# Rescheduling the node LayerNorm, the raw-gather batches and the accumulator clearing into the first LAG steps of the chunk pipeline

A Trainium2 kernel in raw Bass, reviewed for correctness before it was run.

## The reference

~~~python
import numpy as np
import jax
import jax.numpy as jnp
def _softmax(x, axis=-1):
    return jax.nn.softmax(x, axis=axis)
def _gelu(x):
    return jax.nn.gelu(x, approximate=True)
def _silu(x):
    return jax.nn.silu(x)
def _sigmoid(x):
    return jax.nn.sigmoid(x)
def _layernorm(x, axis=-1, eps=1e-05):
    m = jnp.mean(x, axis=axis, keepdims=True)
    v = jnp.var(x, axis=axis, keepdims=True)
    return (x - m) / jnp.sqrt(v + eps)
def _scatter_add(tgt, idx, src, axis=0):
    return tgt.at[idx].add(src)
def _segment_sum(src, seg, n):
    return jax.ops.segment_sum(src, seg, n)
kernel_name = 'mk_gnn_preln_d1_gnn_r8_b88e6f'
def setup_inputs(seed: int=0):
    np.random.seed(seed)
    _w = jnp.asarray
    def _rec_inputs():
        import jax
        import jax.numpy as jnp
        _gk = jax.random.key(seed)
        x = -0.0005121 + 1.001 * jax.random.normal(jax.random.fold_in(_gk, 1), (12500, 64), jnp.float32)
        _s = jax.random.randint(jax.random.fold_in(_gk, 2), (100000,), 0, 12500, jnp.int32)
        _d = jax.random.randint(jax.random.fold_in(_gk, 3), (100000,), 0, 12500, jnp.int32)
        _loop = jnp.arange(12500, dtype=jnp.int32)
        src = jnp.concatenate([_s, _d, _loop])
        dst = jnp.concatenate([_d, _s, _loop])
        _o = jnp.argsort(dst, stable=True)
        src = src[_o]
        dst = dst[_o]
        edge_attr_64 = -9.77346e-05 + 0.999888 * jax.random.normal(jax.random.fold_in(_gk, 12), (212500, 64), jnp.float32)
        return (x, src, dst, edge_attr_64)
    x, src, dst, edge_attr_64 = _rec_inputs()
    def _L0_gnn_setup():
        import jax, jax.numpy as jnp
        import numpy as np
        N_NODES = 6250
        N_EDGES = 100000
        NODE_DIM = 64
        EDGE_DIM = 64
        OUT_DIM = 64
        key = jax.random.key(seed)
        ks = jax.random.split(key, 8)
        y = jax.random.normal(ks[0], (N_NODES, NODE_DIM), jnp.float32)
        edge_x = jax.random.normal(ks[1], (N_EDGES, EDGE_DIM), jnp.float32)
        src = jax.random.randint(ks[2], (N_EDGES,), 0, N_NODES, jnp.int32)
        dst = jax.random.randint(ks[3], (N_EDGES,), 0, N_NODES, jnp.int32)
        d_in = NODE_DIM + EDGE_DIM
        s = 1.0 / np.sqrt(d_in).astype(np.float32)
        W_pre = jax.random.uniform(ks[4], (d_in, d_in), jnp.float32, -s, s)
        b_pre = jax.random.uniform(ks[5], (d_in,), jnp.float32, -s, s)
        W_up = jax.random.uniform(ks[6], (d_in, OUT_DIM), jnp.float32, -s, s)
        b_up = jax.random.uniform(ks[7], (OUT_DIM,), jnp.float32, -s, s)
        return {'y': y, 'edge_x': edge_x, 'src': src, 'dst': dst, 'W_pre': W_pre, 'b_pre': b_pre, 'W_up': W_up, 'b_up': b_up}
    _L0_gnn_all = _L0_gnn_setup()
    _L0_gnn_in = {k: v for k, v in _L0_gnn_all.items() if k in ('W_pre', 'b_pre', 'W_up', 'b_up')}
    del _L0_gnn_all
    return {'x': x, 'src': src, 'dst': dst, 'edge_attr_64': edge_attr_64, 'L0_gnn_W_pre': _L0_gnn_in['W_pre'], 'L0_gnn_b_pre': _L0_gnn_in['b_pre'], 'L0_gnn_W_up': _L0_gnn_in['W_up'], 'L0_gnn_b_up': _L0_gnn_in['b_up']}
def reference(x, src, dst, edge_attr_64, L0_gnn_W_pre, L0_gnn_b_pre, L0_gnn_W_up, L0_gnn_b_up):
    import jax
    import jax.numpy as jnp
    def _L0_gnn_ref(y, edge_x, src, dst, W_pre, b_pre, W_up, b_up):
        import jax, jax.numpy as jnp
        import numpy as np
        N_NODES = 6250
        N_EDGES = 100000
        NODE_DIM = 64
        EDGE_DIM = 64
        OUT_DIM = 64
        msg_in = jnp.concatenate([y[src], edge_x], axis=1)
        msg = jax.nn.relu(msg_in @ W_pre + b_pre)
        num = y.shape[0]
        z_sum = jax.ops.segment_sum(msg, dst, num_segments=num)
        deg = jax.ops.segment_sum(jnp.ones(dst.shape, msg.dtype), dst, num_segments=num)
        z = z_sum / jnp.maximum(deg, 1.0)[:, None]
        h = jax.nn.relu(z @ W_up + b_up) + y
        return jnp.where(deg[:, None] > 0, h, y)
    h = jnp.maximum(_layernorm(x, axis=-1), 0.0)
    x = x + _L0_gnn_ref(h, edge_attr_64, src, dst, L0_gnn_W_pre, L0_gnn_b_pre, L0_gnn_W_up, L0_gnn_b_up)
    return x
_drawn_inputs = setup_inputs
def setup_inputs(seed=0):
    import zlib
    import numpy as np
    out = dict(_drawn_inputs(seed))
    spreads = {}
    factors = {'edge_attr_64': 3.412, 'L0_gnn_b_pre': 7.034}
    for name, (base, spread) in spreads.items():
        noise = np.random.default_rng([zlib.crc32(name.encode()), seed]).standard_normal(out[name].shape)
        drawn = base * np.exp(spread * noise) if base else spread * noise
        out[name] = jnp.asarray(drawn.astype(out[name].dtype))
    for name, factor in factors.items():
        out[name] = (out[name] * factor).astype(out[name].dtype)
    return out
~~~

## The kernel before

This version passed the check below.

Parts that the change does not touch are left out, as marked.

~~~python
import concourse.bass as bass
from concourse import mybir
from contextlib import ExitStack
def gnn_kernel(nc, x, src, dst, edge, W_pre, b_pre, W_up, b_up, out):
    f32, bf16, i32 = mybir.dt.float32, mybir.dt.bfloat16, mybir.dt.int32
    ALU, ACT, AX = mybir.AluOpType, mybir.ActivationFunctionType, mybir.AxisListType
    N, D = x.shape
    E, DE = edge.shape
    F = D + DE
    P = 128
    EPS = 1e-5
    J = 4
    CHUNK = J * P
    CHUNKS = E // CHUNK
    U = 5
    STEPS = CHUNKS // U
    TAIL0 = CHUNKS * CHUNK
    TAIL = E - TAIL0
    WIN = 64
    assert STEPS * U == CHUNKS and STEPS <= P and 0 < TAIL <= P and F == P
    NP = 125
    NK = N // NP
    PIECES = 4
    KA = 13
    KP = NK // PIECES
    RAW = 2
    BATCHES = [(0, 3), (3, 6), (6, 8), (8, 10)]
    assert BATCHES[-1][1] == RAW * U
    assert NP * NK == N and PIECES * KP == NK
    GE = 125
    GT = E // GE
    GN = 500
    GB = -(-N // GN)
    assert GE * GT == E
    ACCW = max(GB * GN, N + WIN)
    FP = 75
    FIN = 2 * FP
    LAG = 3
    LOOP_FIN = STEPS - LAG
    HEAD = 1280
    ZEROINGS = (LAG - 1) * U
    ZW = -(-(ACCW - HEAD) // ZEROINGS)
    EXTRA = (N - LOOP_FIN * FIN) // (2 * NP)
    G_FIN = N // (2 * NP)
    assert LOOP_FIN * FIN + EXTRA * 2 * NP == N and G_FIN * 2 * NP == N
    C = D + 1
    src_steps = src[0:TAIL0].rearrange("(i e) -> i e", i=STEPS)
    dst_steps = dst[0:TAIL0].rearrange("(i e) -> i e", i=STEPS)
    edge_chunks = edge[0:TAIL0, :].rearrange("(c p j) f -> c p j f", p=P, j=J)
    x_nodes = x.rearrange("(p k) f -> p k f", k=NK)
    h_table = nc.dram_tensor("h_table", [N, D], f32)
    h_table_nodes = h_table.rearrange("(p k) f -> p k f", k=NK)
    with ExitStack() as ctx:
        def sb(name, shape, dt=f32):
            return ctx.enter_context(nc.sbuf_tensor(name, shape, dt))
        def sem(name):
            return ctx.enter_context(nc.semaphore(name))
# ... lines 58 to 76 left out
        EROWS = RAW * U * J
# ... lines 78 to 80 left out
        h_nodes = sb("h_nodes", [NP, NK, D])
        base_f = sb("base_f", [STEPS, U])
        acc = sb("acc", [P, 2, ACCW])
        IDX = U * CHUNK
        src_f, dst_f = acc[0:STEPS, 0, HEAD:HEAD + IDX], acc[0:STEPS, 0, HEAD + IDX:HEAD + 2 * IDX]
        first_src = sb("first_src", [P, U, J], i32)
        src_cols = sb("src_cols", [P, STEPS + 1, U, J], i32)
        rel_cols = sb("rel_cols", [P, STEPS, U, J])
        base_row = sb("base_row", [1, CHUNKS + 1], i32)
        base_ok = sb("base_ok", [1, CHUNKS + 1], i32)
        base_min = sb("base_min", [1, STEPS], i32)
        misplaced = sb("misplaced", [1, CHUNKS + 1])
        n_misplaced = sb("n_misplaced", [1, 2])
        assert (CHUNKS + 1) % 2 == 0
        ext = sb("ext", [P, 2])
        outside = sb("outside", [P, 2])
        n_outside_f = sb("n_outside_f", [1, 1])
        n_outside = sb("n_outside", [1, 1], i32)
        comb = [sb(f"comb{u}", [P, J, F]) for u in range(U)]
        src_idx = [sb(f"src_idx{u}", [P, J], i32) for u in range(U)]
        onehot = [sb(f"onehot{u}", [P, J, WIN]) for u in range(U)]
        SLOT = [0, 1, 0, 1, 2]
        assert len(SLOT) == U
        comb_t = [sb(f"comb_t{b}", [F, J, P]) for b in range(3)]
        msg = [sb(f"msg{b}", [P, J, F]) for b in range(3)]
# ... lines 106 to 113 left out
        g_dst = sb("g_dst", [GE, 1], i32)
        g_src = sb("g_src", [GE, 1], i32)
        g_dst_f = sb("g_dst_f", [GE, 1])
        g_onehot = comb[1][0:GE, :, :].rearrange("p j f -> p (j f)")[:, 0:GN]
# ... lines 118 to 120 left out
        x_part, h_part, xh, upd, res = rows[0:5]
        assert EXTRA == 2
        more_sums = [sums, x_area[:, 4 * NP:8 * NP].rearrange("q (c s p) -> q c s p", c=2, s=2)]
        more_x, more_h, more_xh, more_res = (rows[5 + q * EXTRA:5 + (q + 1) * EXTRA] for q in range(4))
        deg_max = sb("deg_max", [NP, 2])
        deg_inv = sb("deg_inv", [NP, 2])
        bank = [ctx.enter_context(nc.psum_tensor(f"bank{i}", [P, 512], f32)) for i in range(8)]
# ... lines 128 to 133 left out
        more_ps = [bank[7], bank[1]]
        src_banks, dst_banks = bank[0:4], bank[4:8]
        x_in = [sem(f"x_in{g}") for g in range(PIECES)]
        first_src_in = sem("first_src_in")
        src_in, dst_in, base_in, tail_in, bias_in, weights_in = (
            sem("src_in"), sem("dst_in"), sem("base_in"), sem("tail_in"), sem("bias_in"), sem("weights_in"))
        consts_made, pool_prep, v_prep = sem("consts_made"), sem("pool_prep"), sem("v_prep")
        src_float, dst_rel = sem("src_float"), sem("dst_rel")
        src_turned, rel_turned = sem("src_turned"), sem("rel_turned")
        src_cols_done, rel_cols_done = sem("src_cols_done"), sem("rel_cols_done")
        var_done, std_done, scale_done = sem("var_done"), sem("std_done"), sem("scale_done")
        iota_wide = sem("iota_wide")
        h_by_act, h_by_dve, h_stored = sem("h_by_act"), sem("h_by_dve"), sem("h_stored")
        e_var_done, e_std_done, e_diff_done, e_ready = (
            sem("e_var_done"), sem("e_std_done"), sem("e_diff_done"), sem("e_ready"))
        acc_zero = sem("acc_zero")
        b_wide_made, bias_multiplied, bias_made = sem("b_wide_made"), sem("bias_multiplied"), sem("bias_made")
        out_cols, counted, flag_ready = sem("out_cols"), sem("counted"), sem("flag_ready")
# ... lines 152 to 164 left out
        g_acc_done = sem("g_acc_done")
        DONE = CHUNKS + 1
        FLAG_MAX = 2 * P + 2 * TAIL + CHUNKS + 1
        def nodes_of(tensor, first, p):
            return tensor[bass.ds(first, 2 * p), :].rearrange("(s p) f -> p s f", s=2)
        def after_loop(k):
            return LOOP_FIN * FIN + (k - LOOP_FIN) * 2 * NP
        def node_piece(g):
            return slice(g * KP, (g + 1) * KP)
        block = ctx.enter_context(nc.Block())
        @block.sync
        def _(sp):
            for g in range(PIECES):
                sp.dma_start(x_sb[:, node_piece(g), :], x_nodes[:, node_piece(g), :]).then_inc(x_in[g], 16)
            def load_edges(i, u):
                sp.dma_start(comb[u][:, :, D:F],
                             edge_chunks[bass.ds(i * U + u, 1), :, :, :].rearrange("c p j f -> (c p) j f")
                             ).then_inc(edge_in[u], 16)
            for u in range(U):
                load_edges(0, u)
            with nc.allow_non_contiguous_dma(reason="one index of each chunk"):
                sp.dma_start(base_row[:, 0:CHUNKS],
                             dst[0:TAIL0].rearrange("(a c e) -> a c e", a=1, e=CHUNK)[:, :, 0]).then_inc(base_in, 16)
            sp.dma_start(base_row[:, CHUNKS:CHUNKS + 1], dst[TAIL0:TAIL0 + 1].rearrange("(a b) -> a b", a=1)
                         ).then_inc(base_in, 16)
            sp.dma_start(b_neg[:, :], b_pre.rearrange("(a f) -> a f", a=1).broadcast_to([P, F])).then_inc(bias_in, 16)
            sp.dma_start(w_pre[:, :], W_pre).then_inc(weights_in, 16)
            sp.dma_start(w_up[:, 0:D], W_up).then_inc(weights_in, 16)
            sp.dma_start(b_up_all[:, :], b_up.rearrange("(a f) -> a f", a=1).broadcast_to([P, D])).then_inc(weights_in, 16)
            sp.dma_start(b_col[:, :], b_pre.rearrange("(f a) -> f a", a=1)).then_inc(weights_in, 16)
            sp.dma_start(tail_src[:, :], src[TAIL0:E].rearrange("(p a) -> p a", a=1)).then_inc(tail_in, 16)
            sp.dma_start(tail_dst[:, 0:1], dst[TAIL0:E].rearrange("(p a) -> p a", a=1)).then_inc(tail_in, 16)
            sp.dma_start(tail_dst[:, 1:2], dst[TAIL0:TAIL0 + 1].rearrange("(p a) -> p a", a=1).broadcast_to([TAIL, 1])
                         ).then_inc(tail_in, 16)
            sp.dma_start(tail_comb[:, D:F], edge[TAIL0:E, :]).then_inc(tail_in, 16)
            for g in range(PIECES):
                sp.wait_ge(h_by_act, g + 1)
                sp.wait_ge(h_by_dve, g + 1)
                sp.dma_start(h_table_nodes[:, node_piece(g), :], h_nodes[:, node_piece(g), :]).then_inc(h_stored, 16)
            def load_part(first, p):
                sp.dma_start(x_part[0:p, :, :], nodes_of(x, first, p)).then_inc(part_in, 16)
                sp.dma_start(h_part[0:p, :, :], nodes_of(h_table, first, p)).then_inc(part_in, 16)
            def store_result(k, first, p):
                sp.wait_ge(res_ready, k + 1)
                sp.dma_start(nodes_of(out, first, p), res[0:p, :, :]).then_inc(stored, 16)
            def loop_step(i, store, load):
                for u in range(U):
                    sp.wait_ge(turned, i * U + (u - U + 1))
                    load_edges(i, u)
                    if u == 0 and store:
                        store_result(i - (LAG + 1), (i - (LAG + 1)) * FIN, FP)
                    if u == 2 and load:
                        if store:
                            sp.wait_ge(stored, 16 * (i - LAG))
                        load_part((i - LAG) * FIN, FP)
            with sp.Fori(1, LAG) as i:
                loop_step(i, False, False)
            loop_step(LAG, False, True)
            with sp.Fori(LAG + 1, STEPS) as i:
                loop_step(i, True, True)
            for e in range(EXTRA):
                first = after_loop(LOOP_FIN + e)
                sp.dma_start(more_x[e], nodes_of(x, first, NP)).then_inc(more_in, 16)
                sp.dma_start(more_h[e], nodes_of(h_table, first, NP)).then_inc(more_in, 16)
            last = LOOP_FIN - 1
            store_result(last, last * FIN, FP)
# ... lines 231 to 236 left out
            with sp.If(flag > 0):
                with sp.Fori(0, GT) as t:
                    sp.wait_ge(g_next, t + 1)
                    sp.dma_start(g_dst[:, :], dst[bass.ds(t * GE, GE)].rearrange("(p a) -> p a", a=1)).then_inc(g_in, 16)
                    sp.dma_start(g_src[:, :], src[bass.ds(t * GE, GE)].rearrange("(p a) -> p a", a=1)).then_inc(g_in, 16)
                    sp.dma_start(comb[0][0:GE, 0, D:F], edge[bass.ds(t * GE, GE), :]).then_inc(g_in, 16)
                with sp.Fori(0, G_FIN) as b:
# ... lines 244 to 250 left out
        def _(pool):
            steps = [0]
            def step(ins):
                steps[0] += 1
                ins.then_inc(pool_prep, 1)
                pool.wait_ge(pool_prep, steps[0])
            step(pool.memset(ident[:, :], 0.0))
            pool.affine_select(out=ident[:, :], in_=ident[:, :], compare_op=ALU.not_equal, fill=1.0,
                               base=0, pattern=[[-1, P]], channel_multiplier=1).then_inc(consts_made, 1)
            pool.iota(iota[:, 0:WIN], pattern=[[1, WIN]], base=0, channel_multiplier=0,
                      allow_small_or_imprecise_dtypes=True).then_inc(consts_made, 1)
            pool.iota(base_min[:, :], pattern=[[FIN, STEPS]], base=-(LAG - 1) * FIN, channel_multiplier=0
                      ).then_inc(consts_made, 1)
            def gather(u, table, index):
                pool.sem_inc(gathers_begun, 1)
                for j in range(J):
                    pool.indirect_dma_start(
                        out=comb[u][:, j, 0:D], out_offset=None, in_=table[:, :],
                        in_offset=bass.IndirectOffsetOnAxis(ap=index[:, j:j + 1], axis=0),
                        bounds_check=N - 1).then_inc(h_in[u], 16)
            def gather_step(i, table):
                for u in range(U):
                    pool.wait_ge(src_idx_set, i * U + (u - U + 1))
                    pool.wait_ge(turned, i * U + (u - U + 1))
                    gather(u, table, src_idx[u])
            pool.wait_ge(first_src_in, 16)
            for u in range(U):
                gather(u, x, first_src[:, u, :])
            for i in range(1, RAW):
                gather_step(i, x)
            pool.wait_ge(h_stored, 16 * PIECES)
            with pool.Fori(RAW, STEPS) as i:
                gather_step(i, h_table)
            pool.wait_ge(tail_in, 16 * 4)
            pool.indirect_dma_start(
                out=tail_comb[:, 0:D], out_offset=None, in_=h_table[:, :],
                in_offset=bass.IndirectOffsetOnAxis(ap=tail_src[:, 0:1], axis=0),
                bounds_check=N - 1).then_inc(tail_h_in, 16)
            pool.wait_ge(flag_ready, 1)
            flag = pool.value_load(n_outside[0:1, 0:1], min_val=0, max_val=FLAG_MAX)
            with pool.If(flag > 0):
                pool.iota(iota[:, :], pattern=[[1, GN]], base=0, channel_multiplier=0,
                          allow_small_or_imprecise_dtypes=True).then_inc(iota_wide, 1)
                with pool.Fori(0, GT) as t:
                    pool.wait_ge(g_in, 48 * t + 48)
                    pool.sem_inc(gathers_begun, 1)
                    pool.indirect_dma_start(
                        out=comb[0][0:GE, 0, 0:D], out_offset=None, in_=h_table[:, :],
                        in_offset=bass.IndirectOffsetOnAxis(ap=g_src[:, 0:1], axis=0),
                        bounds_check=N - 1).then_inc(g_h_in, 16)
            with pool.Else():
                pool.nop()
        @block.scalar
        def _(act):
            act.dma_start(first_src[:, :, :], src[0:IDX].rearrange("(u p j) -> p u j", u=U, p=P)).then_inc(first_src_in, 16)
            act.dma_start(src_f.bitcast(i32), src_steps).then_inc(src_in, 16)
            act.dma_start(dst_f.bitcast(i32), dst_steps).then_inc(dst_in, 16)
            act.wait_ge(v_prep, 1)
            act.activation(eps_root[:, :], eps[:, :], ACT.Sqrt)
            def clear(first, past):
                act.activation(acc[:, :, first:past], zeros[:, 0:1].unsqueeze(1).broadcast_to([P, 2, past - first]), ACT.Copy
                               ).then_inc(acc_zero, 1)
            def root(g):
                ks = node_piece(g)
                act.wait_ge(var_done, g + 1)
                act.activation(rstd[:, ks], var[:, ks], ACT.Sqrt, scale=1.0 / D, bias=eps[0:NP, 0:1]).then_inc(std_done, 1)
            def normalize(g):
                act.wait_ge(scale_done, g + 1)
                for k in range(g * KP, g * KP + KA):
                    last = act.activation(h_nodes[:, k, :], x_sb[:, k, :], ACT.Relu,
                                          scale=rstd[:, k:k + 1], bias=shift[:, k:k + 1])
                last.then_inc(h_by_act, 1)
            def batch_root(b):
                rows = slice(BATCHES[b][0] * J, BATCHES[b][1] * J)
                act.wait_ge(e_var_done, b + 1)
                act.activation(e_rstd[:, rows], e_var[:, rows], ACT.Sqrt, scale=1.0 / D, bias=eps[:, 0:1]
                               ).then_inc(e_std_done, 1)
            act.wait_ge(src_in, 16)
            act.activation(src_f, src_f.bitcast(i32), ACT.Copy).then_inc(src_float, 1)
            root(0)
            root(1)
            normalize(0)
            per_bank = U * J // 4
            src_flat = src_cols[:, 0:STEPS, :, :].rearrange("p i u j -> p i (u j)")
            for q in range(4):
                act.wait_ge(src_turned, q + 1)
                act.activation(src_flat[:, :, q * per_bank:(q + 1) * per_bank],
                               src_banks[q][:, 0:per_bank * STEPS].rearrange("p (m i) -> p i m", m=per_bank),
                               ACT.Copy).then_inc(src_cols_done, 1)
            act.wait_ge(src_cols_done, 4 + 1)
            for u in range(U):
                act.activation(src_idx[u][:, :], src_cols[:, 1, u, :], ACT.Copy).then_inc(src_idx_set, 1)
            root(2)
            batch_root(0)
            normalize(1)
            root(3)
            normalize(2)
            normalize(3)
            clear(0, HEAD)
            def chunk(i, u):
                n = i * U + u
                act.wait_ge(turned, n + 1)
                if not isinstance(i, int) or i > 0:
                    act.activation(src_idx[u][:, :], src_cols[:, bass.ds(i + 1, 1), u, :].rearrange("p a j -> p (a j)"),
                                   ACT.Copy).then_inc(src_idx_set, 1)
                if not isinstance(i, int) or u >= 2:
                    act.wait_ge(multiplied, n - 1)
                act.activation(comb_t[SLOT[u]][:, :, :], ps_t[SLOT[u]][:, :].rearrange("p (j e) -> p j e", j=J), ACT.Copy
                               ).then_inc(evacuated, 1)
            def stage(first, p, sums=sums):
                nodes = acc[:, :, bass.ds(first, 2 * p)].rearrange("q c (s p) -> q c s p", s=2)
                act.activation(sums[:, :, :, 0:p], nodes, ACT.Copy).then_inc(staged, 1)
            for i in range(LAG):
                for u in range(U):
                    chunk(i, u)
                    if (i, u) == (0, 1):
                        batch_root(1)
                    if (i, u) == (0, 4):
                        batch_root(2)
                    if (i, u) == (1, 2):
                        batch_root(3)
                    if i > 0:
                        first = HEAD + ((i - 1) * U + u) * ZW
                        clear(first, min(first + ZW, ACCW))
            act.wait_ge(acc_zero, 1 + ZEROINGS)
            with act.Fori(LAG, STEPS) as i:
                for u in range(U):
                    chunk(i, u)
                    if u == 2:
                        act.wait_ge(added, i * U)
                        act.wait_ge(deg_added, i * U)
                        stage((i - LAG) * FIN, FP)
            act.wait_ge(turned, DONE)
            act.activation(comb_t[SLOT[0]][:, 0, 0:TAIL], ps_t[SLOT[0]][:, 0:TAIL], ACT.Copy).then_inc(evacuated, 1)
            act.wait_ge(added, DONE)
# ... lines 386 to 401 left out
        def _(pe):
            pe.wait_ge(consts_made, 3)
            def turn_indices(values, banks, done):
                per_bank = U * J // 4
                for q in range(4):
                    for m in range(per_bank):
                        u, j = divmod(q * per_bank + m, J)
                        last = pe.transpose(banks[q][:, m * STEPS:(m + 1) * STEPS],
                                            values[:, u * CHUNK + j:(u + 1) * CHUNK:J], ident[0:STEPS, 0:STEPS])
                    last.then_inc(done, 1)
            pe.wait_ge(src_float, 1)
            turn_indices(src_f, src_banks, src_turned)
            pe.wait_ge(dst_rel, U)
            turn_indices(dst_f, dst_banks, rel_turned)
            pe.wait_ge(src_cols_done, 4 + 1)
            def turn(i, u):
# ... lines 418 to 422 left out
            def multiply(u, n):
# ... lines 424 to 427 left out
                last.then_inc(multiplied, 1)
            def sum_window(u, n, first):
                pe.wait_ge(msg_ready, n + 1)
                pe.wait_ge(onehot_ready, n + 1)
                if not first:
                    pe.wait_ge(added, n)
                for j in range(J):
# ... lines 435 to 443 left out
            for i in range(LAG):
                for u in range(U):
# ... lines 446 to 450 left out
                    if n == 1:
                        pe.wait_ge(rel_cols_done, 4)
                        pe.wait_ge(weights_in, 16 * 4)
                    if n >= 1:
# ... lines 455 to 457 left out
            pe.wait_ge(b_wide_made, 1)
            pe.wait_ge(added, LAG * U - 2)
            pe.matmul(ps_bias[:, 0:D], b_wide[:, :], w_up[:, 0:D], start=True, stop=True).then_inc(bias_multiplied, 1)
            pe.wait_ge(out_cols, 1)
# ... lines 462 to 466 left out
            with pe.Fori(LAG, STEPS) as i:
                for u in range(U):
# ... lines 469 to 472 left out
                    if u == 3:
                        pe.wait_ge(staged, i - (LAG - 1))
                        project(FP)
            pe.wait_ge(tail_in, 16 * 4)
# ... lines 477 to 512 left out
        def _(dve):
            steps = [0]
            def step(ins):
                steps[0] += 1
                ins.then_inc(v_prep, 1)
# ... lines 518 to 520 left out
            dve.memset(ones[:, :], 1.0)
            dve.memset(src_cols[:, STEPS, :, :], 0).then_inc(src_cols_done, 1)
            dve.memset(zeros[:, :], 0.0)
            step(dve.memset(eps[:, :], EPS))
            def statistics(rows, st, total, dif, v, done):
                for k, row in enumerate(rows):
                    last = dve.bn_stats(st[:, k, :], row)
                step(last)
                dve.tensor_tensor(total, st[:, :, 1], st[:, :, 4], ALU.add)
                dve.tensor_tensor(dif, st[:, :, 1], st[:, :, 4], ALU.subtract)
                step(dve.tensor_tensor(v, st[:, :, 2], st[:, :, 5], ALU.add))
                step(dve.tensor_tensor(dif, dif, dif, ALU.mult))
                dve.scalar_tensor_tensor(out=v, in0=dif, scalar=D / 4.0, in1=v,
                                         op0=ALU.mult, op1=ALU.add).then_inc(done, 1)
# ... lines 535 to 537 left out
            def scale_relu(rows, r):
                return dve.scalar_tensor_tensor(out=rows, in0=rows, scalar=0.0,
                                                in1=r.unsqueeze(2).broadcast_to(list(rows.shape)),
                                                op0=ALU.max, op1=ALU.mult)
            def node_statistics(g):
                ks = node_piece(g)
                dve.wait_ge(x_in[g], 16)
                statistics([x_sb[:, k, :] for k in range(g * KP, (g + 1) * KP)],
                           stats[:, ks, :], m_sum[:, ks], m_dif[:, ks], var[:, ks], var_done)
            def normalize(g):
                theirs, mine = slice(g * KP, g * KP + KA), slice(g * KP + KA, (g + 1) * KP)
                dve.wait_ge(std_done, g + 1)
                step(dve.reciprocal(rstd[:, node_piece(g)], rstd[:, node_piece(g)]))
                dve.scalar_tensor_tensor(out=shift[:, theirs], in0=m_sum[:, theirs], scalar=-0.5, in1=rstd[:, theirs],
                                         op0=ALU.mult, op1=ALU.mult).then_inc(scale_done, 1)
                step(less_mean(h_nodes[:, mine, :], x_sb[:, mine, :], m_sum[:, mine]))
                scale_relu(h_nodes[:, mine, :], rstd[:, mine]).then_inc(h_by_dve, 1)
            def batch_statistics(b):
                first, past = BATCHES[b]
                ts = slice(first * J, past * J)
                for n in range(first, past):
                    dve.wait_ge(h_in[n % U], 16 * J * (n // U + 1))
                statistics([comb[n % U][:, j, 0:D] for n in range(first, past) for j in range(J)],
                           e_stats[:, ts, :], e_sum[:, ts], e_dif[:, ts], e_var[:, ts], e_var_done)
                for n in range(first, past):
                    own = comb[n % U][:, :, 0:D]
                    last = less_mean(own, own, e_sum[:, n * J:(n + 1) * J])
                last.then_inc(e_diff_done, 1)
            def batch_normalize(b):
                first, past = BATCHES[b]
                ts = slice(first * J, past * J)
                dve.wait_ge(e_std_done, b + 1)
                step(dve.reciprocal(e_rstd[:, ts], e_rstd[:, ts]))
                dve.wait_ge(e_diff_done, b + 1)
                for n in range(first, past):
                    last = scale_relu(comb[n % U][:, :, 0:D], e_rstd[:, n * J:(n + 1) * J])
                last.then_inc(e_ready, 1)
            node_statistics(0)
            node_statistics(1)
            normalize(0)
            node_statistics(2)
            batch_statistics(0)
            normalize(1)
            batch_normalize(0)
            dve.wait_ge(dst_in, 16)
            step(dve.tensor_copy(base_f[:, :], dst_f.bitcast(i32).rearrange("i (u e) -> i u e", u=U)[:, :, 0]))
            for u in range(U):
                part = dst_f[:, u * CHUNK:(u + 1) * CHUNK]
                dve.tensor_scalar(part, part.bitcast(i32), base_f[:, u:u + 1], None, ALU.subtract).then_inc(dst_rel, 1)
            node_statistics(3)
            normalize(2)
            per_bank = U * J // 4
            rel_flat = rel_cols[:, :, :, :].rearrange("p i u j -> p i (u j)")
            for q in range(4):
                dve.wait_ge(rel_turned, q + 1)
                dve.tensor_copy(rel_flat[:, :, q * per_bank:(q + 1) * per_bank],
                                dst_banks[q][:, 0:per_bank * STEPS].rearrange("p (m i) -> p i m", m=per_bank)
                                ).then_inc(rel_cols_done, 1)
            normalize(3)
            dve.wait_ge(rel_cols_done, 4)
            dve.wait_ge(consts_made, 3)
            dve.wait_ge(base_in, 32)
            step(dve.tensor_tensor(base_ok[:, 0:CHUNKS].rearrange("a (i u) -> a i u", u=U),
                                   base_row[:, 0:CHUNKS].rearrange("a (i u) -> a i u", u=U),
                                   base_min[:, :].unsqueeze(2).broadcast_to([1, STEPS, U]), ALU.max))
            dve.tensor_scalar(base_ok[:, CHUNKS:CHUNKS + 1], base_row[:, CHUNKS:CHUNKS + 1],
                              float(LOOP_FIN * FIN), float(N - 1), ALU.max, ALU.min)
            dve.tensor_scalar(base_ok[:, LAG * U:CHUNKS], base_ok[:, LAG * U:CHUNKS], 0.0, float(N - 1), ALU.max, ALU.min)
            step(dve.tensor_scalar(base_ok[:, 0:LAG * U], base_ok[:, 0:LAG * U], 0.0, float(HEAD - WIN), ALU.max, ALU.min))
            dve.wait_ge(bias_in, 16)
            step(dve.tensor_scalar(b_neg[:, :], b_neg[:, :], -1.0, None, ALU.mult))
            dve.wait_ge(acc_zero, 1)
            def one_hot(i, u):
                rel = rel_cols[:, bass.ds(i, 1), u, :].rearrange("p a j -> p (a j)")
                dve.tensor_tensor(onehot[u][:, :, :],
                                  iota[:, 0:WIN].unsqueeze(1).broadcast_to([P, J, WIN]),
                                  rel.unsqueeze(2).broadcast_to([P, J, WIN]), ALU.is_equal).then_inc(onehot_ready, 1)
            def message(u, n):
                dve.wait_ge(multiplied, n + 1)
                dve.tensor_tensor(msg[SLOT[u]][:, :, :], ps_m[SLOT[u]][:, :].rearrange("p (j f) -> p j f", j=J),
                                  b_neg[:, :].unsqueeze(1).broadcast_to([P, J, F]), ALU.max).then_inc(msg_ready, 1)
            def add_window(u, n):
                base = dve.value_load(base_ok[0:1, bass.ds(n, 1)], min_val=0, max_val=N - 1)
                z, deg = acc[:, 0, bass.ds(base, WIN)], acc[:, 1, bass.ds(base, WIN)]
# ... lines 622 to 633 left out
            def update(k, p, ps, xh_rows, o):
                dve.wait_ge(projected, k + 1)
                ps = ps[0:p, 0:2 * C].rearrange("p (s c) -> p s c", s=2)
                dve.tensor_scalar(deg_max[0:p, :], ps[:, :, D], 1.0, None, ALU.max).then_inc(f_max, 1)
                dve.wait_ge(f_max, k + 1)
                dve.reciprocal(deg_inv[0:p, :], deg_max[0:p, :]).then_inc(f_inv, 1)
# ... lines 640 to 642 left out
                                         op0=ALU.max, op1=ALU.mult).then_inc(upd_made, 1)
                dve.wait_ge(xh_made, k + 1)
                dve.wait_ge(upd_made, k + 1)
                dve.tensor_tensor(o, upd[0:p, :, :], xh_rows, ALU.add).then_inc(res_ready, 1)
            def finish(k, p, loaded):
                dve.wait_ge(part_in, 32 * loaded + 32)
                add_parts(x_part[0:p, :, :], h_part[0:p, :, :], xh[0:p, :, :])
                update(k, p, ps_f, xh[0:p, :, :], res[0:p, :, :])
            for i in range(LAG):
                for u in range(U):
                    n = i * U + u
                    one_hot(i, u)
                    if n == 0:
                        batch_statistics(1)
                    if n >= 1:
                        message((u - 1) % U, n - 1)
                    if n == 1:
                        batch_normalize(1)
                    if n >= 2:
                        add_window((u - 2) % U, n - 2)
                    if n == U - 2:
                        batch_statistics(2)
                    if n == U - 1:
                        batch_normalize(2)
                    if n == U + 1:
                        batch_statistics(3)
                    if n == U + 2:
                        batch_normalize(3)
            dve.wait_ge(tail_in, 16 * 4)
            step(dve.tensor_copy(tail_dst_f[:, :], tail_dst[:, :]))
            step(dve.tensor_tensor(tail_rel[:, :], tail_dst_f[:, 0:1], tail_dst_f[:, 1:2], ALU.subtract))
            dve.tensor_scalar(tail_out[:, 0:1], tail_rel[:, :], float(WIN), None, ALU.is_ge)
            dve.tensor_scalar(tail_out[:, 1:2], tail_rel[:, :], 0.0, None, ALU.is_lt)
            step(dve.tensor_scalar(tail_onehot[:, :], iota[0:TAIL, 0:WIN], tail_rel[:, 0:1], None, ALU.is_equal))
            dve.wait_ge(weights_in, 16 * 4)
            dve.tensor_copy(b_wide[:, :], b_col[:, 0:1].broadcast_to([F, P])).then_inc(b_wide_made, 1)
            step(dve.tensor_tensor(misplaced[:, :], base_row[:, :], base_ok[:, :], ALU.not_equal))
            step(dve.tensor_reduce(n_misplaced[:, :], misplaced[:, :].rearrange("a (s c) -> a s c", s=2), AX.X, ALU.add))
            all_rel = rel_cols[:, :, :, :].rearrange("p i u j -> p (i u j)")
            step(dve.tensor_reduce(ext[:, 0:1], all_rel, AX.X, ALU.max))
            step(dve.tensor_reduce(ext[:, 1:2], all_rel, AX.X, ALU.min))
            dve.tensor_scalar(outside[:, 0:1], ext[:, 0:1], float(WIN), None, ALU.is_ge)
            dve.tensor_scalar(outside[:, 1:2], ext[:, 1:2], 0.0, None, ALU.is_lt).then_inc(out_cols, 1)
            dve.wait_ge(bias_multiplied, 1)
            dve.tensor_tensor(b_last[:, 0:D], ps_bias[:, 0:D], b_up_all[:, :], ALU.add).then_inc(bias_made, 1)
            dve.wait_ge(counted, 1)
            step(dve.tensor_reduce(n_outside_f[:, :], ps_cnt[0:1, 0:2], AX.X, ALU.add))
            dve.tensor_copy(n_outside[:, :], n_outside_f[:, :]).then_inc(flag_ready, 1)
            dve.wait_ge(acc_zero, 1 + ZEROINGS)
            with dve.Fori(LAG, STEPS) as i:
                for u in range(U):
                    n = i * U + u
# ... lines 695 to 697 left out
                    if u == 4:
                        finish(i - LAG, FP, i - LAG)
            message(U - 1, CHUNKS - 1)
            add_window(U - 2, CHUNKS - 2)
# ... lines 702 to 722 left out
            with dve.If(flag > 0):
# ... lines 724 to 726 left out
                with dve.Fori(0, GT) as t:
# ... lines 728 to 731 left out
                    with dve.Fori(0, GB) as b:
                        m = t * GB + b
                        dve.wait_ge(g_dst_ready, m + t + 1)
                        dve.tensor_scalar(g_onehot, iota[0:GE, :], g_dst_f[:, 0:1], None, ALU.is_equal).then_inc(g_hot, 1)
                        dve.wait_ge(g_hot, m + 1)
                        dve.tensor_scalar(g_dst_f[:, :], g_dst_f[:, :], float(GN), None, ALU.subtract).then_inc(g_dst_ready, 1)
                        z, deg = acc[:, 0, bass.ds(b * GN, GN)], acc[0:GE, 1, bass.ds(b * GN, GN)]
                        dve.tensor_tensor(deg, deg, g_onehot, ALU.add).then_inc(g_added, 1)
# ... lines 740 to 748 left out
_INS = ['x', 'src', 'dst', 'edge_attr_64', 'L0_gnn_W_pre', 'L0_gnn_b_pre', 'L0_gnn_W_up', 'L0_gnn_b_up']
_OUTS = [((12500, 64), 'float32')]
def kernel(**inputs):
# ... lines 752 to 757 left out
    for name in _INS:
        a = _np.ascontiguousarray(inputs[name])
        arrays[f"in_{name}_dram"] = a
        args.append(nc.dram_tensor(f"in_{name}_dram", a.shape, _mybir.dt.from_np(a.dtype), kind="ExternalInput").ap())
    for i, (shape, dtype) in enumerate(_OUTS):
        dt = _mybir.dt.from_np(_np.dtype(dtype))
        args.append(nc.dram_tensor(f"out_{i}_dram", shape, dt, kind="ExternalOutput").ap())
# ... lines 765 to 768 left out
~~~

## The change

The change shortens the prologue so that the chunk pipeline starts earlier. Only the first two pieces of node normalization stay wholly or partly in front of the chunk loop; the rest is interleaved with the first chunks, and the Scalar engine takes 20 of every 25 rows in two halves per piece. Gathers from raw `x`, normalized on the fly, now cover all LAG steps in batches of two chunks, so the normalized table is needed only from step 3. The accumulator is cleared in eight wider strips, starting at chunk 7.

~~~diff
--- before.py
+++ after.py
@@ -20,13 +20,10 @@
     assert STEPS * U == CHUNKS and STEPS <= P and 0 < TAIL <= P and F == P
     NP = 125
     NK = N // NP
     PIECES = 4
-    KA = 13
+    KA = 20
     KP = NK // PIECES
-    RAW = 2
-    BATCHES = [(0, 3), (3, 6), (6, 8), (8, 10)]
-    assert BATCHES[-1][1] == RAW * U
     assert NP * NK == N and PIECES * KP == NK
     GE = 125
     GT = E // GE
     GN = 500
@@ -35,11 +32,14 @@
     ACCW = max(GB * GN, N + WIN)
     FP = 75
     FIN = 2 * FP
     LAG = 3
+    RAW = LAG
+    BATCHES = [(n, min(n + 2, RAW * U)) for n in range(0, RAW * U, 2)]
     LOOP_FIN = STEPS - LAG
     HEAD = 1280
-    ZEROINGS = (LAG - 1) * U
+    ZERO0 = 7
+    ZEROINGS = LAG * U - ZERO0
     ZW = -(-(ACCW - HEAD) // ZEROINGS)
     EXTRA = (N - LOOP_FIN * FIN) // (2 * NP)
     G_FIN = N // (2 * NP)
     assert LOOP_FIN * FIN + EXTRA * 2 * NP == N and G_FIN * 2 * NP == N
@@ -173,8 +173,9 @@
             return slice(g * KP, (g + 1) * KP)
         block = ctx.enter_context(nc.Block())
         @block.sync
         def _(sp):
+            sp.dma_start(first_src[:, :, :], src[0:IDX].rearrange("(u p j) -> p u j", u=U, p=P)).then_inc(first_src_in, 16)
             for g in range(PIECES):
                 sp.dma_start(x_sb[:, node_piece(g), :], x_nodes[:, node_piece(g), :]).then_inc(x_in[g], 16)
             def load_edges(i, u):
                 sp.dma_start(comb[u][:, :, D:F],
@@ -197,9 +198,9 @@
             sp.dma_start(tail_dst[:, 1:2], dst[TAIL0:TAIL0 + 1].rearrange("(p a) -> p a", a=1).broadcast_to([TAIL, 1])
                          ).then_inc(tail_in, 16)
             sp.dma_start(tail_comb[:, D:F], edge[TAIL0:E, :]).then_inc(tail_in, 16)
             for g in range(PIECES):
-                sp.wait_ge(h_by_act, g + 1)
+                sp.wait_ge(h_by_act, 2 * g + 2)
                 sp.wait_ge(h_by_dve, g + 1)
                 sp.dma_start(h_table_nodes[:, node_piece(g), :], h_nodes[:, node_piece(g), :]).then_inc(h_stored, 16)
             def load_part(first, p):
                 sp.dma_start(x_part[0:p, :, :], nodes_of(x, first, p)).then_inc(part_in, 16)
@@ -301,9 +302,8 @@
             with pool.Else():
                 pool.nop()
         @block.scalar
         def _(act):
-            act.dma_start(first_src[:, :, :], src[0:IDX].rearrange("(u p j) -> p u j", u=U, p=P)).then_inc(first_src_in, 16)
             act.dma_start(src_f.bitcast(i32), src_steps).then_inc(src_in, 16)
             act.dma_start(dst_f.bitcast(i32), dst_steps).then_inc(dst_in, 16)
             act.wait_ge(v_prep, 1)
             act.activation(eps_root[:, :], eps[:, :], ACT.Sqrt)
@@ -313,11 +313,11 @@
             def root(g):
                 ks = node_piece(g)
                 act.wait_ge(var_done, g + 1)
                 act.activation(rstd[:, ks], var[:, ks], ACT.Sqrt, scale=1.0 / D, bias=eps[0:NP, 0:1]).then_inc(std_done, 1)
-            def normalize(g):
+            def normalize(g, half):
                 act.wait_ge(scale_done, g + 1)
-                for k in range(g * KP, g * KP + KA):
+                for k in range(g * KP + half * (KA // 2), g * KP + (KA // 2, KA)[half]):
                     last = act.activation(h_nodes[:, k, :], x_sb[:, k, :], ACT.Relu,
                                           scale=rstd[:, k:k + 1], bias=shift[:, k:k + 1])
                 last.then_inc(h_by_act, 1)
             def batch_root(b):
@@ -328,9 +328,9 @@
             act.wait_ge(src_in, 16)
             act.activation(src_f, src_f.bitcast(i32), ACT.Copy).then_inc(src_float, 1)
             root(0)
             root(1)
-            normalize(0)
+            normalize(0, 0)
             per_bank = U * J // 4
             src_flat = src_cols[:, 0:STEPS, :, :].rearrange("p i u j -> p i (u j)")
             for q in range(4):
                 act.wait_ge(src_turned, q + 1)
@@ -339,14 +339,12 @@
                                ACT.Copy).then_inc(src_cols_done, 1)
             act.wait_ge(src_cols_done, 4 + 1)
             for u in range(U):
                 act.activation(src_idx[u][:, :], src_cols[:, 1, u, :], ACT.Copy).then_inc(src_idx_set, 1)
-            root(2)
+            normalize(0, 1)
             batch_root(0)
-            normalize(1)
-            root(3)
-            normalize(2)
-            normalize(3)
+            normalize(1, 0)
+            batch_root(1)
             clear(0, HEAD)
             def chunk(i, u):
                 n = i * U + u
                 act.wait_ge(turned, n + 1)
@@ -362,16 +360,29 @@
                 act.activation(sums[:, :, :, 0:p], nodes, ACT.Copy).then_inc(staged, 1)
             for i in range(LAG):
                 for u in range(U):
                     chunk(i, u)
-                    if (i, u) == (0, 1):
-                        batch_root(1)
-                    if (i, u) == (0, 4):
+                    n = i * U + u
+                    if n == 0:
+                        normalize(1, 1)
+                    if n == 1:
+                        root(2)
                         batch_root(2)
-                    if (i, u) == (1, 2):
+                    if n == 2:
+                        normalize(2, 0)
+                    if n == 3:
+                        normalize(2, 1)
                         batch_root(3)
-                    if i > 0:
-                        first = HEAD + ((i - 1) * U + u) * ZW
+                    if n == 4:
+                        root(3)
+                    if n == 5:
+                        normalize(3, 0)
+                    if n == 6:
+                        normalize(3, 1)
+                    if n >= 7 and n % 2 and (n + 1) // 2 < len(BATCHES):
+                        batch_root((n + 1) // 2)
+                    if n >= ZERO0:
+                        first = HEAD + (n - ZERO0) * ZW
                         clear(first, min(first + ZW, ACCW))
             act.wait_ge(acc_zero, 1 + ZEROINGS)
             with act.Fori(LAG, STEPS) as i:
                 for u in range(U):
@@ -574,28 +585,8 @@
                 last.then_inc(e_ready, 1)
             node_statistics(0)
             node_statistics(1)
             normalize(0)
-            node_statistics(2)
-            batch_statistics(0)
-            normalize(1)
-            batch_normalize(0)
-            dve.wait_ge(dst_in, 16)
-            step(dve.tensor_copy(base_f[:, :], dst_f.bitcast(i32).rearrange("i (u e) -> i u e", u=U)[:, :, 0]))
-            for u in range(U):
-                part = dst_f[:, u * CHUNK:(u + 1) * CHUNK]
-                dve.tensor_scalar(part, part.bitcast(i32), base_f[:, u:u + 1], None, ALU.subtract).then_inc(dst_rel, 1)
-            node_statistics(3)
-            normalize(2)
-            per_bank = U * J // 4
-            rel_flat = rel_cols[:, :, :, :].rearrange("p i u j -> p i (u j)")
-            for q in range(4):
-                dve.wait_ge(rel_turned, q + 1)
-                dve.tensor_copy(rel_flat[:, :, q * per_bank:(q + 1) * per_bank],
-                                dst_banks[q][:, 0:per_bank * STEPS].rearrange("p (m i) -> p i m", m=per_bank)
-                                ).then_inc(rel_cols_done, 1)
-            normalize(3)
-            dve.wait_ge(rel_cols_done, 4)
             dve.wait_ge(consts_made, 3)
             dve.wait_ge(base_in, 32)
             step(dve.tensor_tensor(base_ok[:, 0:CHUNKS].rearrange("a (i u) -> a i u", u=U),
                                    base_row[:, 0:CHUNKS].rearrange("a (i u) -> a i u", u=U),
@@ -605,9 +596,26 @@
             dve.tensor_scalar(base_ok[:, LAG * U:CHUNKS], base_ok[:, LAG * U:CHUNKS], 0.0, float(N - 1), ALU.max, ALU.min)
             step(dve.tensor_scalar(base_ok[:, 0:LAG * U], base_ok[:, 0:LAG * U], 0.0, float(HEAD - WIN), ALU.max, ALU.min))
             dve.wait_ge(bias_in, 16)
             step(dve.tensor_scalar(b_neg[:, :], b_neg[:, :], -1.0, None, ALU.mult))
-            dve.wait_ge(acc_zero, 1)
+            dve.wait_ge(dst_in, 16)
+            step(dve.tensor_copy(base_f[:, :], dst_f.bitcast(i32).rearrange("i (u e) -> i u e", u=U)[:, :, 0]))
+            for u in range(U):
+                part = dst_f[:, u * CHUNK:(u + 1) * CHUNK]
+                dve.tensor_scalar(part, part.bitcast(i32), base_f[:, u:u + 1], None, ALU.subtract).then_inc(dst_rel, 1)
+            batch_statistics(0)
+            normalize(1)
+            batch_normalize(0)
+            batch_statistics(1)
+            per_bank = U * J // 4
+            rel_flat = rel_cols[:, :, :, :].rearrange("p i u j -> p i (u j)")
+            for q in range(4):
+                dve.wait_ge(rel_turned, q + 1)
+                dve.tensor_copy(rel_flat[:, :, q * per_bank:(q + 1) * per_bank],
+                                dst_banks[q][:, 0:per_bank * STEPS].rearrange("p (m i) -> p i m", m=per_bank)
+                                ).then_inc(rel_cols_done, 1)
+            batch_normalize(1)
+            dve.wait_ge(rel_cols_done, 4)
             def one_hot(i, u):
                 rel = rel_cols[:, bass.ds(i, 1), u, :].rearrange("p a j -> p (a j)")
                 dve.tensor_tensor(onehot[u][:, :, :],
                                   iota[:, 0:WIN].unsqueeze(1).broadcast_to([P, J, WIN]),
@@ -651,24 +659,30 @@
             for i in range(LAG):
                 for u in range(U):
                     n = i * U + u
                     one_hot(i, u)
-                    if n == 0:
-                        batch_statistics(1)
                     if n >= 1:
                         message((u - 1) % U, n - 1)
-                    if n == 1:
-                        batch_normalize(1)
+                    if n == 2:
+                        dve.wait_ge(acc_zero, 1)
                     if n >= 2:
                         add_window((u - 2) % U, n - 2)
-                    if n == U - 2:
+                    if n == 1:
+                        node_statistics(2)
                         batch_statistics(2)
-                    if n == U - 1:
+                    if n == 2:
                         batch_normalize(2)
-                    if n == U + 1:
+                        normalize(2)
+                    if n == 3:
                         batch_statistics(3)
-                    if n == U + 2:
+                    if n == 4:
                         batch_normalize(3)
+                        node_statistics(3)
+                    if n == 5:
+                        normalize(3)
+                    if n >= 7 and n % 2 and (n + 1) // 2 < len(BATCHES):
+                        batch_statistics((n + 1) // 2)
+                        batch_normalize((n + 1) // 2)
             dve.wait_ge(tail_in, 16 * 4)
             step(dve.tensor_copy(tail_dst_f[:, :], tail_dst[:, :]))
             step(dve.tensor_tensor(tail_rel[:, :], tail_dst_f[:, 0:1], tail_dst_f[:, 1:2], ALU.subtract))
             dve.tensor_scalar(tail_out[:, 0:1], tail_rel[:, :], float(WIN), None, ALU.is_ge)
~~~

## The check

The check is the build for the chip, then a run in the instruction-level simulator with its race detector on. The run must end, and the outputs must be finite and agree with the reference within bounds. The ways it can end:

A. it passes
B. a data race: two accesses to the same memory (SBUF, PSUM or DRAM) that nothing orders, a PSUM bank conflict among them
C. a semaphore race: a wait that different increments can meet, or an increment or clear that is not ordered with a wait and can change what the wait sees
D. deadlock or hang: instructions wait on each other for ever, whether the build finds the cycle, the simulator stops, or the run times out
E. NaN or inf turns up in an output or on the way
F. wrong values: finite, but they differ from the reference by more than the check allows
G. a read of memory that was never written or still holds another tile's data, or an access out of bounds
H. the build refuses the kernel: no space, an operand or instruction that the hardware rules do not allow, or a check of the builder such as low-precision accumulation
I. the chip stops the program with an error

## The review, before the run

Numbers: E = 212500, CHUNKS = 415, STEPS = 83, U = 5, LAG = RAW = 3, KP = 25, KA = 20. There are 8 batches, the last being (14, 15). ZEROINGS = 8 and ZW = 1411.

**Least trusted: the sync queue's wait for the h table against the interleaved normalization.** The sync stream issues `load_edges(0, u)` for step 0 only. It then runs `for g in range(PIECES)` with `sp.wait_ge(h_by_act, 2 * g + 2)` and `sp.wait_ge(h_by_dve, g + 1)`. Edge loads for step 1 come after that, in `with sp.Fori(1, LAG) as i: loop_step(i, False, False)`. No other visible queue writes `comb[u][:, :, D:F]`. So chunk 5 has no edge half until `h_by_act` is 8 and `h_by_dve` is 4.

The Scalar engine's increments of `h_by_act`:
- Before the loop: `normalize(0, 0)`, `normalize(0, 1)`, `normalize(1, 0)`, giving 3.
- After chunk 0: `normalize(1, 1)`, giving 4.
- After chunks 2 and 3: both halves of piece 2, giving 6.
- After chunks 5 and 6: both halves of piece 3, giving 8.

Chunk 5 begins with `act.wait_ge(turned, n + 1)`, that is `turned >= 6`. The sixth increment comes from the Tensor engine transposing the whole of `comb[0]` for step 1. The body of `turn` is not shown, but it must wait for that edge load, since `comb_t` holds all F rows and `edge_in` guards them. The sync engine stands at g = 3, needing 8 with the count at 6.

The cycle is: sync waits for piece 3, piece 3 on Scalar waits for `turned >= 6`, the transpose waits for step 1 edges, and those wait for sync.

The Vector side probably closes a second cycle. `normalize(3)` sits at n = 5 behind `message(4, 4)`, which needs `multiplied >= 5`. If the Tensor engine issues `turn(1, 0)` before the multiply of chunk 4, as the LAG loop suggests, `h_by_dve` stays at 3.

The old code finished all four normalizations before its chunk loop, so the same sync order was harmless.

**Does anything stop earlier?**
- Prologue: batches 0 and 1 have their statistics, root and normalize in matching order on Vector and Scalar. `e_std_done >= 2` is met by `batch_root(1)` before chunk 0.
- Batch 2 spans chunks 4 and 5. Its wait `h_in[0] >= 128` needs the chunk 5 gather, which needs only `turned >= 1` and `src_idx_set >= 1`; both are available.
- `root(2)` follows `node_statistics(2)` at Vector n = 1. `root(3)` follows `node_statistics(3)` at n = 4. Both can be met, so execution reaches chunk 5.

**Checked and safe**
- Clearing: strips start at 1280, and 8 × 1411 = 11288 covers 11284. They overwrite `src_f` and `dst_f` only after `turned >= 8`, which follows both index transposes on the Tensor engine.
- `dve.wait_ge(acc_zero, 1)` at n = 2 still precedes the first `add_window`.
- `x_area` reuse: `load_part` follows the full `h_by_act` and `h_by_dve` waits in sync order, so `x_sb` is no longer in use.
- `src_idx[u]` is rewritten only after `turned` shows that the previous gather landed.
- `first_src` on the sync queue keeps its own semaphore and its Pool wait.
- `EROWS` grows from 40 to 60, a few hundred bytes per partition if the arrays follow it. The allocation lines are hidden, so a small space risk remains.
- Numerics of `scale_relu` and the row statistics are unchanged. No new table mixing gives wrong data.

Chances: A 3%, B 1%, C 1%, D 92%, E 0.5%, F 0.5%, G 0.5%, H 1%, I 0.5%.

Forecast: D

## The result

The version deadlocked.

~~~text
DeadlockException: Deadlock detected!
simulate(): machine quiescent with 18 timeline(s) still parked — deadlock:
  core 0 I-1111: parked on SemWait { wait: SyncWait { sync_type: semaphore, id: 138, ant_name: Some("edge_in0"), wait_mode: sem_ge_imm, wait_value: Some(32), wait_reg: None }, receive_overhead_ns: 12 }
  core 0 I-1934: parked on SemWait { wait: SyncWait { sync_type: semaphore, id: 152, ant_name: Some("multiplied"), wait_mode: sem_ge_imm, wait_value: Some(5), wait_reg: None }, receive_overhead_ns: 7 }
  core 0 I-1936: parked on DeviceAcquire { device: Engine { engine: DVE, component: WAIT_STAGE }, role: OTHER, parts: DeviceParts { mask: 65535, mode: 0 } }
  core 0 I-455: parked on SemWait { wait: SyncWait { sync_type: semaphore, id: 148, ant_name: Some("src_idx_set"), wait_mode: sem_ge_imm, wait_value: Some(6), wait_reg: None }, receive_overhead_ns: 8 }
  core 0 I-776: parked on SemWait { wait: SyncWait { sync_type: semaphore, id: 150, ant_name: Some("turned"), wait_mode: sem_ge_imm, wait_value: Some(6), wait_reg: None }, receive_overhead_ns: 8 }
  core 0 I-777: parked on DeviceAcquire { device: Engine { engine: Activation, component: WAIT_STAGE }, role: OTHER, parts: DeviceParts { mask: 65535, mode: 0 } }
  core 0 I-779: parked on DeviceAcquire { device: Engine { engine: Activation, component: WAIT_STAGE }, role: OTHER, parts: DeviceParts { mask: 65535, mode: 0 } }
  core 0 I-780: parked on DeviceAcquire { device: Engine { engine: Activation, component: WAIT_STAGE }, role: OTHER, parts: DeviceParts { mask: 65535, mode: 0 } }
  core 0 I-781: parked on DeviceAcquire { device: Engine { engine: Activation, component: WAIT_STAGE }, role: OTHER, parts: DeviceParts { mask: 65535, mode: 0 } }
  core 0 I-782: parked on DeviceAcquire { device: Engine { engine: Activation, component: WAIT_STAGE }, role: OTHER, parts: DeviceParts { mask: 65535, mode: 0 } }
  core 0 I-783: parked on DeviceAcquire { device: Engine { engine: Activation, component: WAIT_STAGE }, role: OTHER, parts: DeviceParts { mask: 65535, mode: 0 } }
  core 0 I-784: parked on DeviceAcquire { device: Engine { engine: Activation, component: WAIT_STAGE }, role: OTHER, parts: DeviceParts { mask: 65535, mode: 0 } }
  core 0 I-785: parked on DeviceAcquire { device: Engine { engine: Activation, component: WAIT_STAGE }, role: OTHER, parts: DeviceParts { mask: 65535, mode: 0 } }
  core 0 I-790: parked on DeviceAcquire { device: Engine { engine: Activation, component: ISSUE_QUEUE }, role: OTHER, parts: DevicePar
~~~

## The repair

A later version passed the same check. Against the failing version:

~~~diff
--- before.py
+++ after.py
@@ -192,39 +192,43 @@
             sp.dma_start(w_pre[:, :], W_pre).then_inc(weights_in, 16)
             sp.dma_start(w_up[:, 0:D], W_up).then_inc(weights_in, 16)
             sp.dma_start(b_up_all[:, :], b_up.rearrange("(a f) -> a f", a=1).broadcast_to([P, D])).then_inc(weights_in, 16)
             sp.dma_start(b_col[:, :], b_pre.rearrange("(f a) -> f a", a=1)).then_inc(weights_in, 16)
             sp.dma_start(tail_src[:, :], src[TAIL0:E].rearrange("(p a) -> p a", a=1)).then_inc(tail_in, 16)
             sp.dma_start(tail_dst[:, 0:1], dst[TAIL0:E].rearrange("(p a) -> p a", a=1)).then_inc(tail_in, 16)
             sp.dma_start(tail_dst[:, 1:2], dst[TAIL0:TAIL0 + 1].rearrange("(p a) -> p a", a=1).broadcast_to([TAIL, 1])
                          ).then_inc(tail_in, 16)
             sp.dma_start(tail_comb[:, D:F], edge[TAIL0:E, :]).then_inc(tail_in, 16)
+            def load_next_edges(i, u):
+                sp.wait_ge(turned, i * U + (u - U + 1))
+                load_edges(i, u)
             for g in range(PIECES):
                 sp.wait_ge(h_by_act, 2 * g + 2)
                 sp.wait_ge(h_by_dve, g + 1)
                 sp.dma_start(h_table_nodes[:, node_piece(g), :], h_nodes[:, node_piece(g), :]).then_inc(h_stored, 16)
+                for u in {1: (0, 1), 2: (2, 3, 4)}.get(g, ()):
+                    load_next_edges(1, u)
             def load_part(first, p):
                 sp.dma_start(x_part[0:p, :, :], nodes_of(x, first, p)).then_inc(part_in, 16)
                 sp.dma_start(h_part[0:p, :, :], nodes_of(h_table, first, p)).then_inc(part_in, 16)
             def store_result(k, first, p):
                 sp.wait_ge(res_ready, k + 1)
                 sp.dma_start(nodes_of(out, first, p), res[0:p, :, :]).then_inc(stored, 16)
             def loop_step(i, store, load):
                 for u in range(U):
-                    sp.wait_ge(turned, i * U + (u - U + 1))
-                    load_edges(i, u)
+                    load_next_edges(i, u)
                     if u == 0 and store:
                         store_result(i - (LAG + 1), (i - (LAG + 1)) * FIN, FP)
                     if u == 2 and load:
                         if store:
                             sp.wait_ge(stored, 16 * (i - LAG))
                         load_part((i - LAG) * FIN, FP)
-            with sp.Fori(1, LAG) as i:
+            for i in range(2, LAG):
                 loop_step(i, False, False)
             loop_step(LAG, False, True)
             with sp.Fori(LAG + 1, STEPS) as i:
                 loop_step(i, True, True)
             for e in range(EXTRA):
                 first = after_loop(LOOP_FIN + e)
                 sp.dma_start(more_x[e], nodes_of(x, first, NP)).then_inc(more_in, 16)
                 sp.dma_start(more_h[e], nodes_of(h_table, first, NP)).then_inc(more_in, 16)
             last = LOOP_FIN - 1
~~~

## Which parts matter

Each of these was run through the same check:

- only the part of the repair at lines 201 to 201 (from `for g in range(PIECES):`) of the failing version: deadlocked, as before
- only the part of the repair at lines 221 to 221 (from `with sp.Fori(1, LAG) as i:`) of the failing version: deadlocked, as before
- the repair without its part at lines 205 to 205 (from `def load_part(first, p):`) of the failing version: deadlocked, as before
- the repair without its part at lines 213 to 214 (from `sp.wait_ge(turned, i * U + (u - U + 1))`) of the failing version: passed the check
- the repair without its part at lines 221 to 221 (from `with sp.Fori(1, LAG) as i:`) of the failing version: failed with a data race ("RaceCondition: Single-core race (core 0) / WRITE(comb2) without proper synchronization with prior op READ(comb2) which is PE instruction #113, but this WRITE is only synchronized with PE instructions through #104. The current op is SDMA packets on HWDGE queue of SP (qSPDynamicHW) engines 0,1,2,3,4,5,6,7,8,9,10,11,12,13,14,15 (#32 on engine 0). / Prior Instruction I-1160 :  PE Matmult wait:S[h_in2]>=128 out=[dt.float32@bank0_set:[[512, 128], [1, 128]]] in=[dt.float32@ident_set:[[128, 128], [1, 128]], dt.float32@comb2_set:[[512, 128], [1, 128]]] start_tens")

## Why

**The fault.** The sync stream's order of table stores and step 1 edge loads was left unchanged while the producers it waits for moved behind work that the same stream has yet to feed.

In code order the sync stream issues `load_edges(0, u)` for step 0. It then walks `for g in range(PIECES)` with `sp.wait_ge(h_by_act, 2 * g + 2)` and `sp.wait_ge(h_by_dve, g + 1)`. Only after all four stores does it reach `with sp.Fori(1, LAG) as i:`, which loads the edges of step 1.

- **Scalar.** Before the chunk loop it raises `h_by_act` three times. It does so once more after chunk 0 and twice more after chunks 2 and 3. Increments 7 and 8 come from `normalize(3, 0)` and `normalize(3, 1)`, which stand behind `chunk(1, 0)` and `chunk(1, 1)`.
- **Vector.** It reaches `h_by_dve` 3 at n = 2. The fourth increment is in `normalize(3)` at n = 5, after `message(4, 4)`.
- **Sync.** At g = 2 the needs are 6 and 3, and they are met. At g = 3 the needs are 8 and 4.

The printed waits fit this state:

- `edge_in0` with value 32 is the second edge load into `comb[0]`, which is chunk 5. It lies behind sync's g = 3 wait.
- `turned` with value 6 is Scalar's `act.wait_ge(turned, n + 1)` at n = 5.
- `multiplied` with value 5 is Vector's `message(4, 4)`, ahead of `normalize(3)`.
- `src_idx_set` with value 6 is Pool at i = 2, u = 0 (10 − 4). The sixth increment is inside Scalar's chunk 5.

So sync waits at g = 3 for Scalar's piece 3. Scalar stands earlier, at chunk 5, waiting for its transpose. The transpose waits for an edge load that sync has coded after g = 3. Vector closes a second cycle: `multiplied` is still below 5 while the transpose of chunk 5 is stuck, so the multiply of chunk 4 is held behind that transpose.

Before the change all the node normalizations on Scalar and Vector stood ahead of their chunk loops, so the same sync order could finish.

**The repair.** The working part is `for u in {1: (0, 1), 2: (2, 3, 4)}.get(g, ()):` with `load_next_edges(1, u)`. It issues all five step 1 loads before the g = 3 wait. Each keeps its guard, `turned >= u + 1`, and those transposes use step 0 edges that are already requested. Chunks 5 and 6 can then run, and piece 3 gets its increments. This reorders the issue and leaves no wait weaker, so it is a cure. The repair without this part deadlocked, though by the code that run loads no step 1 edges at all, so it does not test the old order.

The new start `for i in range(2, LAG):` goes with it. Without that part step 1 is loaded a second time. The repeat for u = 2 waits only for `turned >= 3`, which says nothing of chunk 7's read of `comb[2]`. The tool named that pair: a write of `comb2` against a Tensor read that waits for `h_in2` at 128, the second gather into that buffer. The repeated load stands after the g = 3 store, so that run had already passed the old deadlock point. On its own the new start deadlocked, and by the code it leaves step 1 with no edge loads at all.

The helper `load_next_edges` alone changed nothing. It is needed only because the early loads call it. Its use inside `loop_step` is tidying: the repair without that part passed.

**Not settled.** The list is cut off, so sync's own parked entry is not printed. The engine of the `edge_in0` waiter is not named either. That it is the Tensor engine's `turn`, with the multiply of chunk 4 coded behind it, is inferred from the two counts held back, since the body of `turn` is left out. Loading all step 1 edges ahead of the whole store loop was not run.

## On a chip

It would hang on a chip as well: the cycle lies in the program order of in-order engine streams and in semaphore values that are never reached, and no simulator rule enters into it. This rests on the code and on the Trainium skill's "Debugging Trainium Hangs", which lists an unsatisfiable set of semaphore waits as a cause of kernel hangs. No chip run is shown.

## The review in hindsight

The review was right in both letter and cause. The deciding step was to count Scalar's increments of `h_by_act` against their place in the chunk loop, and to set that beside the position of the sync stream: "The sync engine stands at g = 3, needing 8 with the count at 6." It had already noticed that the only visible edge loads for chunk 5 come after that wait in the same stream.

It predicted `turned >= 6` and `multiplied >= 5`, and both appear in the message. It marked the Vector cycle as probable, on the condition that the Tensor engine issues `turn(1, 0)` before the multiply of chunk 4, and the `multiplied` wait then bore it out.

It also argued that nothing would stop earlier, by walking the batch 2 gather and the two late roots. The Pool wait for `src_idx_set` at 6 agrees, since it means that Pool had already issued every step 1 gather. The places it called safe were not touched by the repair, which passed.

## What to carry to other kernels

When work moves from a prologue into a pipelined loop, find every wait on its semaphore in other streams and list what those streams issue after the wait. If a loop trip that makes an increment the wait depends on needs, ahead of that increment, something issued after that wait, the streams deadlock, however harmless the order was before. When a load is then moved earlier to break the cycle, keep its wait for the buffer's earlier reader and take it out of its old place: here the run that issued it twice failed with a write racing a read of the same buffer.
